# A change to a kernel

A Trainium2 kernel in raw Bass. Each change is traced through the code before it is run; then its result is given, and at the end why.

## The inputs

From the reference program:

~~~python
kernel_name = 'mk_prb_d1_jaxref_r4_b30741'
_drawn_inputs = setup_inputs
def setup_inputs(seed: int=0):
    np.random.seed(seed)
    _w = jnp.asarray
    def _L0_attn_setup():
        import jax, jax.numpy as jnp
        import numpy as np
        import math
        D_MODEL = 256
        NUM_HEADS = 16
        def alibi_slopes(num_heads):
            x = (2 ** 8) ** (1.0 / num_heads)
            return jnp.array([1.0 / x ** (i + 1) for i in range(num_heads)], dtype=jnp.float32)
        key = jax.random.key(seed)
        k1, k2 = jax.random.split(key)
        x = jax.random.normal(k1, (4, 512, D_MODEL), dtype=jnp.float32)
        W_kqv = jax.random.normal(k2, (3 * D_MODEL, D_MODEL), dtype=jnp.float32) * (1.0 / math.sqrt(D_MODEL))
        return {'x': x, 'W_kqv': W_kqv}
    _L0_attn_in = _L0_attn_setup()
    def _L0_ffn_setup():
        import jax, jax.numpy as jnp
        import numpy as np
        B, S, D = (1, 512, 256)
        E, K, F = (8, 2, 352)
        NS = 2
        SCALE = 2.5
        def _swiglu_mlp(x, wg, wu, wd):
            return jax.nn.silu(x @ wg) * (x @ wu) @ wd
        key = jax.random.key(seed)
        ks = jax.random.split(key, 8)
        s = 0.02
        return {'hidden_states': jax.random.normal(ks[0], (B, S, D), jnp.float32), 'gate_w': jax.random.normal(ks[1], (E, D), jnp.float32) * s, 'w_gate': jax.random.normal(ks[2], (E, D, F), jnp.float32) * s, 'w_up': jax.random.normal(ks[3], (E, D, F), jnp.float32) * s, 'w_down': jax.random.normal(ks[4], (E, F, D), jnp.float32) * s, 'sw_gate': jax.random.normal(ks[5], (D, F * NS), jnp.float32) * s, 'sw_up': jax.random.normal(ks[6], (D, F * NS), jnp.float32) * s, 'sw_down': jax.random.normal(ks[7], (F * NS, D), jnp.float32) * s}
    _L0_ffn_in = _L0_ffn_setup()
    _d = {'L0_attn_x': _L0_attn_in['x'], 'L0_attn_W_kqv': _L0_attn_in['W_kqv'], 'L0_ffn_gate_w': _L0_ffn_in['gate_w'], 'L0_ffn_w_gate': _L0_ffn_in['w_gate'], 'L0_ffn_w_up': _L0_ffn_in['w_up'], 'L0_ffn_w_down': _L0_ffn_in['w_down'], 'L0_ffn_sw_gate': _L0_ffn_in['sw_gate'], 'L0_ffn_sw_up': _L0_ffn_in['sw_up'], 'L0_ffn_sw_down': _L0_ffn_in['sw_down']}
    _x0 = _d['L0_attn_x']
    _d['L0_attn_x'] = jax.random.normal(jax.random.fold_in(jax.random.key(seed), 1), (8, 1024, 256), dtype=_x0.dtype)
    del _x0
    return _d
def setup_inputs(seed=0):
    import zlib
    import numpy as np
    out = dict(_drawn_inputs(seed))
    spreads = {}
    factors = {}
    for name, (base, spread) in spreads.items():
        noise = np.random.default_rng([zlib.crc32(name.encode()), seed]).standard_normal(out[name].shape)
        drawn = base * np.exp(spread * noise) if base else spread * noise
        out[name] = jnp.asarray(drawn.astype(out[name].dtype))
    for name, factor in factors.items():
        out[name] = (out[name] * factor).astype(out[name].dtype)
    return out
~~~

## The kernel

This version passes the check below. Parts that the changes do not touch are left out, as marked.

~~~python
from contextlib import ExitStack
import numpy as np
import concourse.bass as bass
from concourse import mybir
F32 = mybir.dt.float32
F32R = mybir.dt.float32r
I32 = mybir.dt.int32
ALU = mybir.AluOpType
ACT = mybir.ActivationFunctionType
AX = mybir.AxisListType
ds = bass.ds
P = 128
B, S, D = 8, 1024, 256
T = B * S
H, HD = 16, 16
E, F = 8, 352
NS = 2
EA = E + NS
KD = D // P
FC = [128, 128, 96]
NBLK = T // P
TT = 512
TB = TT // P
NT = T // TT
MOE_TILES = 2 * T // P + E
EPS = 1e-5
ROUTE_SCALE = 2.5
GU = 2 * F
DN = len(FC) * D
GROUPS = B * H // 4
GH = 4
HQ = S // 2
NK = S // P
QR = 4 * HD
S1_ROWS = QR + 2
S2_ROWS = QR + 3
def hold(eng, sem, value, passed):
    eng.wait_ge(sem, value).then_inc(passed, 1)
class Chain:
    def __init__(self, eng, sem, base=0, passed=None):
        self.eng, self.sem, self.base, self.passed, self.k = eng, sem, base, passed, 0
    def link(self, ins):
        ins.then_inc(self.sem, 1)
        self.k += 1
        if self.passed is None:
            self.eng.wait_ge(self.sem, self.base + self.k)
        else:
            hold(self.eng, self.sem, self.base + self.k, self.passed)
def steps(eng, n, unroll, emit, apart=1, lead=1):
    turns = (n - lead - apart) // unroll
    for j in range(lead):
        emit(j, j % unroll, j // unroll, j == 0, False)
    with eng.Fori(0, turns) as i:
        for u in range(lead, lead + unroll):
            emit(i * unroll + u, u % unroll, i + u // unroll, False, False)
    for j in range(lead + turns * unroll, n):
        emit(j, j % unroll, j // unroll, False, j == n - 1)
def build(nc, x, wqkv, gate_wt, w_gate, w_up, w_down, sw_gate, sw_up, sw_down, ident_in, tri_in, ali, out):
    with ExitStack() as kernel_ctx:
        def dram(name, shape, dt=F32):
            return nc.dram_tensor(name, shape, dt, kind="Internal").ap()
# ... lines 62 to 71 left out
        def sb(name, shape, dt=F32):
            return kernel_ctx.enter_context(nc.sbuf_tensor(name, shape, dt))
        keep = dict(
            ctx=kernel_ctx,
            ident=sb("ident", [P, P]),
            logits=sb("logits", [P, NBLK * E]),
            pick=sb("pick", [P, 2, NBLK]),
            slot=sb("slot", [P, 2, NBLK]),
            count=sb("count", [P, E]),
            em8=sb("em8", [P, E]),
        )
        with ExitStack() as early_ctx:
            def sb(name, shape, dt=F32):
                return early_ctx.enter_context(nc.sbuf_tensor(name, shape, dt))
            keep.update(
                gu32=sb("gu32", [P, KD, GU]), dn32=sb("dn32", [P, DN]),
                shared_gu=[sb(f"shared_gu_{h}", [P, KD * NS * GU], F32R) for h in ("hi", "lo")],
                shared_dn=[sb(f"shared_dn_{h}", [P, NS * DN], F32R) for h in ("hi", "lo")],
                slot_i=sb("slot_i", [P, 2, NBLK], I32),
                token=sb("token", [P, NBLK], I32),
            )
            project(nc, keep, scratch, x, wqkv, gate_wt, sw_gate, sw_up, sw_down, ident_in, tri_in, ali)
            experts(nc, keep, scratch, x, w_gate, w_up, w_down)
        attend(nc, keep, scratch, out)
def split_expert(pool, g, keep, gu, dn, n_all, e, done, count):
    gu32, dn32 = keep["gu32"], keep["dn32"]
    wg = [w[:].rearrange("p (k e f) -> p k e f", k=KD, e=n_all)[:, :, e] for w in gu]
    dv = [([w[0:r, e * DN + c0:e * DN + c1] for w in dn], dn32[0:r, c0:c1])
          for r, c0, c1 in ((P, 0, 2 * D), (FC[2], 2 * D, 3 * D))]
    g.tensor_copy(wg[0], gu32[:]).then_inc(done, 1)
    for (hi, lo), src in dv:
        g.tensor_copy(hi, src).then_inc(done, 1)
    pool.wait_ge(done, count + 3)
    g.tensor_tensor(wg[1], gu32[:], wg[0].bitcast(F32), ALU.subtract).then_inc(done, 1)
    for (hi, lo), src in dv:
        g.tensor_tensor(lo, src, hi.bitcast(F32), ALU.subtract).then_inc(done, 1)
    pool.wait_ge(done, count + 6)
def load_expert(eng, keep, g, u, d, landed):
    gu32, dn32 = keep["gu32"], keep["dn32"]
    eng.dma_start(gu32[:, :, 0:F], g.rearrange("(k p) f -> p k f", p=P)).then_inc(landed, 16)
    eng.dma_start(gu32[:, :, F:2 * F], u.rearrange("(k p) f -> p k f", p=P)).then_inc(landed, 16)
    eng.dma_start(dn32[:, 0:2 * D].rearrange("p (c d) -> p c d", c=2),
                  d[0:2 * P].rearrange("(c p) d -> p c d", p=P)).then_inc(landed, 16)
    eng.dma_start(dn32[0:FC[2], 2 * D:3 * D], d[2 * P:F]).then_inc(landed, 16)
def stage(nc, ctx, keep):
    def sb(name, shape, dt=F32):
        return ctx.enter_context(nc.sbuf_tensor(name, shape, dt))
    def ps(name, shape, dt=F32):
        return ctx.enter_context(nc.psum_tensor(name, shape, dt))
    def sem(name):
        return keep["ctx"].enter_context(nc.semaphore(name))
    return sb, ps, sem
def project(nc, keep, scratch, x, wqkv, gate_wt, sw_gate, sw_up, sw_down, ident_in, tri_in, ali):
    with ExitStack() as ctx:
        sb, ps, sem = stage(nc, ctx, keep)
        ident, logits, pick, slot, count, em8 = (keep[k] for k in ("ident", "logits", "pick", "slot", "count", "em8"))
        w32 = sb("w32", [P, KD, 3 * D])
        w_hi, w_lo = sb("w_hi", [P, KD, 3 * D], F32R), sb("w_lo", [P, KD, 3 * D], F32R)
        g32 = sb("g32", [P, KD, E])
        g_hi, g_lo = sb("g_hi", [P, KD, E], F32R), sb("g_lo", [P, KD, E], F32R)
        tri, ones = sb("tri", [P, P]), sb("ones", [P, P])
        x_sb = [sb(f"x{i}", [P, TB, D]) for i in range(2)]
        xn = [sb(f"xn{i}", [P, TB, D]) for i in range(2)]
# ... lines 135 to 137 left out
        v_out = [sb(f"v_out{i}", [P, TB, D]) for i in range(2)]
# ... lines 139 to 141 left out
        top, chosen = sb("top", [P, NBLK]), sb("chosen", [P, 2, NBLK, E])
        both, carry, run = (sb(n, [P, E, NBLK]) for n in ("both", "carry", "run"))
        region = sb("region", [P, E])
        zeros = cmp_a[:].rearrange("p n e -> p (n e)").bitcast(I32)
        p_xt = ps("p_xt", [P, KD, TT])
        p_qk = [ps(f"p_qk{i}", [P, TT]) for i in range(2)]
        p_v = ps("p_v", [P, TB, D])
        p_g = ps("p_g", [P, TT])
        names = ("w_in ali_st const_in iota_done x_in0 x_in1 ve_ready pow_ready xn_ready xt_ps xt_hi_ok xt_lo_ok "
                 "qk_ps qk_hi_ok qk_lo_ok v_ps v_ok g_ps g_read m_ready cnt_ps "
                 "passed xn_st0 xn_st1 qk_st0 qk_st1 v_st0 v_st1 zero_st dve_ln dve_sel dve_pro pool_pro "
                 "sw_in split")
        s = {n: sem("a_" + n) for n in names.split()}
        block = ctx.enter_context(nc.Block())
        @block.sync
        def _(sp):
            sp.dma_start(w32[:], wqkv.rearrange("(k p) n -> p k n", p=P)).then_inc(s["w_in"], 16)
            sp.dma_start(g32[:], gate_wt.rearrange("(k p) e -> p k e", p=P)).then_inc(s["w_in"], 16)
            sp.dma_start(ident[:], ident_in).then_inc(s["const_in"], 16)
            sp.dma_start(tri[:], tri_in).then_inc(s["const_in"], 16)
            sp.dma_start(scratch["ali"], ali).then_inc(s["ali_st"], 16)
            for i in range(2):
                sp.sem_inc(s[f"qk_st{i}"], 16)
                sp.sem_inc(s[f"v_st{i}"], 16)
            vr = scratch["v"].rearrange("(n b p) d -> n p b d", p=P, b=TB)
            def load_shared(i):
                cols = slice(i * F, (i + 1) * F)
                load_expert(sp, keep, sw_gate[:, cols], sw_up[:, cols], sw_down[cols], s["sw_in"])
            def tile(n, u, turn, first, last):
                pick_n = (lambda a, m: a[m]) if isinstance(n, int) else (
                    lambda a, m: a[ds(m, 1)].rearrange("o p b d -> p (o b) d"))
                if first:
                    load_shared(0)
                sp.wait_ge(s["qk_lo_ok"], 4 * n + 4)
                for hl in range(2):
                    sp.dma_start(scratch["qk"][hl].rearrange("(c p) t -> p c t", p=P)[:, :, ds(n * TT, TT)],
                                 qk_out[u][:, hl].bitcast(F32)).then_inc(s[f"qk_st{u}"], 16)
                sp.wait_ge(s["v_ok"], n + 1)
                sp.dma_start(pick_n(vr, n), v_out[u][:]).then_inc(s[f"v_st{u}"], 16)
            steps(sp, NT, 2, tile, apart=2)
            sp.wait_ge(s["split"], 6)
            load_shared(1)
            for i in range(2):
                sp.wait_ge(s[f"xn_st{i}"], 16 * (NT // 2))
                sp.wait_ge(s[f"qk_st{i}"], 32 * (NT // 2) + 16)
                sp.wait_ge(s[f"v_st{i}"], 16 * (NT // 2 + 1))
            sp.wait_ge(s["ali_st"], 16)
            sp.wait_ge(s["zero_st"], 16)
        @block.gpsimd
        def _(pool):
# ... lines 192 to 216 left out
            for n in range(2):
                power(n)
                store(n, n)
                load(n + 2, n)
            def tile(n, u, turn, first, last):
                if not (isinstance(n, int) and n + 2 >= NT):
                    power(n + 2)
                    store(n + 2, u)
                    if not (isinstance(n, int) and n + 4 >= NT):
                        load(n + 4, u)
            steps(pool, NT, 2, tile, apart=4)
            for i in range(NS):
                pool.wait_ge(s["sw_in"], 64 * (i + 1))
                split_expert(pool, g, keep, keep["shared_gu"], keep["shared_dn"], NS, i, s["split"], 6 * i)
        @block.vector
        def _(dve):
            v = nc.vector
            pro = Chain(dve, s["dve_pro"])
            dve.wait_ge(s["w_in"], 32)
            pro.link(v.tensor_copy(w_hi[:], w32[:]))
            pro.link(v.tensor_copy(g_hi[:], g32[:]))
            pro.link(v.tensor_tensor(w_lo[:], w32[:], w_hi[:].bitcast(F32), ALU.subtract))
            pro.link(v.tensor_tensor(g_lo[:], g32[:], g_hi[:].bitcast(F32), ALU.subtract))
            pro.link(v.memset(carry[:], 1.0))
            pro.link(v.memset(carry[:, :, 0:1], 0.0))
            dve.wait_ge(s["iota_done"], 5)
            LN_LINKS = 6
            def moments(n, u, turn):
                c = Chain(dve, s["dve_ln"], n * LN_LINKS, s["passed"])
                dve.wait_ge(s[f"x_in{u}"], 16 * (turn + 1))
                for b in range(TB):
                    last = v.bn_stats(stats[:, b], x_sb[u][:, b])
                c.link(last)
                for b in range(TB):
                    last = v.bn_aggr(mv[:, b], stats[:, b])
                c.link(last)
                v.tensor_scalar(ve[:], mv[:, :, 1], EPS, None, ALU.add).then_inc(s["ve_ready"], 1)
                return c
            def normalise(c, n, u, turn):
                dve.wait_ge(s["pow_ready"], n + 1)
                c.link(v.tensor_tensor(newt[:], root[:], root[:], ALU.mult))
                c.link(v.tensor_tensor(newt[:], newt[:], ve[:], ALU.mult))
                c.link(v.tensor_scalar(newt[:], newt[:], -0.5, 1.5, ALU.mult, ALU.add))
                c.link(v.tensor_tensor(newt[:], newt[:], root[:], ALU.mult))
                if not (isinstance(n, int) and n < 2):
                    dve.wait_ge(s[f"xn_st{u}"], 16 * turn)
                for b in range(TB):
                    last = v.tensor_scalar(xn[u][:, b], x_sb[u][:, b], mv[:, b, 0:1], newt[:, b:b + 1],
                                           ALU.subtract, ALU.mult)
                last.then_inc(s["xn_ready"], 1)
                assert c.k == LN_LINKS
            for n in range(2):
                normalise(moments(n, n, 0), n, n, 0)
            def split_x(n, u):
                dve.wait_ge(s["xt_hi_ok"], n + 1)
                v.tensor_tensor(xt_lo[u][:], p_xt[:], xt_hi[u][:].bitcast(F32), ALU.subtract).then_inc(s["xt_lo_ok"], 1)
            split_x(0, 0)
            def tile(n, u, turn, first, last):
                ahead = not (isinstance(n, int) and n + 2 >= NT)
                if ahead:
                    c = moments(n + 2, u, turn + 1)
                for chunk in range(4):
                    if chunk == 2:
                        if not last:
                            split_x(n + 1, 1 - u)
                        if ahead:
                            normalise(c, n + 2, u, turn + 1)
                    dve.wait_ge(s["qk_hi_ok"], 4 * n + (chunk + 1))
                    v.scalar_tensor_tensor(qk_out[u][:, 1, chunk], p_qk[chunk % 2][:], 1.0 if chunk < 2 else 1 / 16,
                                           qk_out[u][:, 0, chunk].bitcast(F32), ALU.mult,
                                           ALU.subtract).then_inc(s["qk_lo_ok"], 1)
                    if chunk == 1:
                        dve.wait_ge(s["g_ps"], n + 1)
                        v.tensor_copy(logits[:, ds(n * TB * E, TB * E)], p_g[:, 0:TB * E]).then_inc(s["g_read"], 1)
            steps(dve, NT, 2, tile, apart=2)
            c = Chain(dve, s["dve_sel"])
            dve.wait_ge(s["g_read"], NT)
            dve.wait_ge(s["zero_st"], 16)
            lg = logits[:].rearrange("p (n e) -> p n e", e=E)
            em = em8[:, None, :].to_broadcast([P, NBLK, E])
            wide = lambda a: a[:, :, None].to_broadcast([P, NBLK, E])
            def pick_top(src, k):
                c.link(v.tensor_reduce(top[:], src, AX.X, ALU.max))
                c.link(v.tensor_tensor(cmp_a[:], src, wide(top), ALU.is_equal))
# ... lines 301 to 322 left out
        def _(act):
            a = nc.scalar
            def split_x(n, u):
                act.wait_ge(s["xt_ps"], n + 1)
                a.copy(xt_hi[u][:], p_xt[:]).then_inc(s["xt_hi_ok"], 1)
            split_x(0, 0)
            def tile(n, u, turn, first, last):
                act.wait_ge(s[f"qk_st{u}"], 32 * turn + 16)
                for c in range(4):
                    if c == 2 and not last:
                        split_x(n + 1, 1 - u)
                    act.wait_ge(s["qk_ps"], 4 * n + (c + 1))
                    a.mul(qk_out[u][:, 0, c], p_qk[c % 2][:], 1.0 if c < 2 else 1 / 16).then_inc(s["qk_hi_ok"], 1)
                act.wait_ge(s[f"v_st{u}"], 16 * (turn + 1))
                act.wait_ge(s["v_ps"], n + 1)
                a.copy(v_out[u][:], p_v[:]).then_inc(s["v_ok"], 1)
            steps(act, NT, 2, tile)
        @block.tensor
        def _(pe):
            t = nc.tensor
            pe.wait_ge(s["const_in"], 32)
            pe.wait_ge(s["iota_done"], 5)
            pe.wait_ge(s["dve_pro"], 4)
            def turn_x(n, u):
                pe.wait_ge(s["xn_ready"], n + 1)
                for b in range(TB):
                    for k in range(KD):
                        last = t.transpose(p_xt[:, k, b * P:(b + 1) * P], xn[u][:, b, k * P:(k + 1) * P], ident[:])
                last.then_inc(s["xt_ps"], 1)
            turn_x(0, 0)
            def products(dst, lhs, rhs):
                n = 0
                for k in range(KD):
                    for a, b in ((0, 0), (0, 1), (1, 0)):
                        last = t.matmul(dst, lhs[a](k), rhs[b](k), start=(n == 0), stop=(n == 3 * KD - 1))
                        n += 1
                return last
            def tile(n, u, turn, first, last):
                pe.wait_ge(s["xt_lo_ok"], n + 1)
                xs = lambda b: [lambda k, w=w: w[u][:, k, b * P:(b + 1) * P] for w in (xt_hi, xt_lo)]
                if not first:
                    pe.wait_ge(s["g_read"], n)
                for b in range(TB):
                    ins = products(p_g[:, b * E:(b + 1) * E], xs(b), [lambda k, w=w: w[:, k] for w in (g_hi, g_lo)])
                ins.then_inc(s["g_ps"], 1)
                for c in range(4):
                    if c == 2 and not last:
                        turn_x(n + 1, 1 - u)
                    if not (first and c < 2):
                        pe.wait_ge(s["qk_lo_ok"], 4 * n + c - 1)
                    products(p_qk[c % 2][:], [lambda k, w=w: w[:, k, c * P:(c + 1) * P] for w in (w_hi, w_lo)],
                             [lambda k, w=w: w[u][:, k] for w in (xt_hi, xt_lo)]).then_inc(s["qk_ps"], 1)
                if not first:
                    pe.wait_ge(s["v_ok"], n)
                for b in range(TB):
                    ins = products(p_v[:, b], xs(b), [lambda k, w=w: w[:, k, 2 * D:3 * D] for w in (w_hi, w_lo)])
                ins.then_inc(s["v_ps"], 1)
            steps(pe, NT, 2, tile)
            pe.wait_ge(s["m_ready"], 1)
            chosen_by = both[:].rearrange("p e n -> p (e n)")
            t.matmul(p_qk[0][:], tri[:], chosen_by, start=True, stop=True)
            t.matmul(p_qk[1][:], ones[:], chosen_by, start=True, stop=True).then_inc(s["cnt_ps"], 1)
def experts(nc, keep, scratch, x, w_gate, w_up, w_down):
    with ExitStack() as ctx:
        sb, ps, sem = stage(nc, ctx, keep)
        ident, count = keep["ident"], keep["count"]
        wgu = [sb(f"wgu_{h}", [P, KD * E * GU], F32R) for h in ("hi", "lo")]
        wdn = [sb(f"wdn_{h}", [P, E * DN], F32R) for h in ("hi", "lo")]
        slot_c, token_c = sb("slot_c", [P, 2, TB], I32), sb("token_c", [P, TB], I32)
        XB = 4
        x_sb = [sb(f"xe{i}", [P, D]) for i in range(XB)]
        ids = [sb(f"ids{i}", [P, 1], I32) for i in range(XB)]
        xt = [[sb(f"xet_{h}{i}", [P, KD, P], F32R) for i in range(2)] for h in ("hi", "lo")]
        gated, h_sb = sb("gated", [P, F]), sb("h_sb", [P, F])
        ht = [[sb(f"ht_{h}{i}", [P, 3, P], F32R) for i in range(2)] for h in ("hi", "lo")]
        y_sb = [sb(f"y{i}", [P, D]) for i in range(XB)]
        tile_no, t_exp = gated[0:1, 0:MOE_TILES], gated[0:1, MOE_TILES:2 * MOE_TILES]
        t_cmp, t_blk = h_sb[0:1, P:P + MOE_TILES], sb("t_blk", [1, MOE_TILES])
        w_off_i, blk_i = sb("w_off_i", [1, 2, MOE_TILES], I32), sb("blk_i", [1, MOE_TILES], I32)
        nt_i, nt_f = sb("nt_i", [P, E], I32), sb("nt_f", [P, E])
        base, end, one8 = sb("base", [P, E]), sb("end", [P, E]), sb("one8", [P, E])
        adj = sb("adj", [P, E])
        yslot = h_sb[:, 0:2 * NBLK].rearrange("p (k n) -> p k n", k=2)
        keep_slot, pick = keep["slot"], keep["pick"]
        p_x = ps("pe_x", [P, KD, P])
        p_gate, p_up = ps("p_gate", [P, 512]), ps("p_up", [P, 512])
# ... lines 409 to 416 left out
        sh, rt = stream("sh", "r_in0 r_in1 r_in2 r_in3"), stream("rt", "id_in0 id_in1 id_in2 id_in3")
        def io(eng, q, n, src, dst, ids_of=None, residual=None):
            def load(j, u, free):
                if free is not None:
# ... lines 421 to 446 left out
            def store(j, u):
                eng.wait_ge(q["y_free"], j + 2)
                eng.dma_start(dst[ds(j * P, P)], y_sb[u][:]).then_inc(q[f"y_st{u}"], 16)
            steps(eng, n, XB, step, apart=XB - 1)
            store(n - 1, (n - 1) % XB)
            for i in range(XB):
                eng.wait_ge(q[f"y_st{i}"], 16 * (n // XB + 1))
        @block.gpsimd
        def _(pool):
            g = nc.gpsimd
            g.memset(one8[:], 1.0).then_inc(s["pool_pro"], 1)
            g.iota(tile_no, [[1, MOE_TILES]], base=0, channel_multiplier=0,
                   allow_small_or_imprecise_dtypes=True).then_inc(s["pool_pro"], 1)
            with pool.Fori(0, NT) as n:
                g.tensor_copy(slot_c[:], keep["slot_i"][:, :, ds(n * TB, TB)]).then_inc(s["copied"], 1)
                g.tensor_copy(token_c[:], keep["token"][:, ds(n * TB, TB)]).then_inc(s["copied"], 1)
                hold(pool, s["copied"], 2 * n + 2, s["passed"])
                for c in range(2):
                    for b in range(TB):
                        g.indirect_dma_start(
                            scratch["lists"], bass.IndirectOffsetOnAxis(slot_c[:, c, b:b + 1], 0),
                            token_c[:, b:b + 1], None).then_inc(s["scat"], 16)
                hold(pool, s["scat"], n * (16 * 2 * TB) + 16 * 2 * TB, s["passed"])
            for e in range(E):
                load_expert(pool, keep, w_gate[e], w_up[e], w_down[e], s["w_in"])
                pool.wait_ge(s["w_in"], 64 * (e + 1))
                split_expert(pool, g, keep, wgu, wdn, E, e, s["split"], 6 * e)
            def step(j, u, turn, first, last):
                hold(pool, rt[f"id_in{u}"], 16 * (turn + 1), s["passed"])
                g.indirect_dma_start(x_sb[u][:], None, scratch["xn"],
                                     bass.IndirectOffsetOnAxis(ids[u][:], 0)).then_inc(rt[f"x_in{u}"], 16)
            steps(pool, MOE_TILES, XB, step)
        def pe_stream(pe, q, n, subs, gu, dn, gu_off, dn_off):
            t = nc.tensor
            n_exp = NS if subs == NS else E
            def turn_x(j, u, turn):
                pe.wait_ge(q[f"x_in{u}"], 16 * (turn + 1))
                for k in range(KD):
                    last = t.transpose(p_x[:, k], x_sb[u][:, k * P:(k + 1) * P], ident[:])
                last.then_inc(q["xt_ps"], 1)
# ... lines 487 to 512 left out
            def step(j, u, turn, first, last):
                if first:
                    turn_x(0, 0, 0)
                for sub in range(subs):
                    job = subs * j + sub
                    off = gu_off(pe, j, sub)
                    if not (isinstance(job, int) and job < 2):
                        jd = j - (2 // subs)
                        down(jd, sub, job_parity(subs, u % 2, sub), dn_off(pe, jd, sub))
                    if not (first and sub == 0):
                        turn_h(job - 1)
                    if sub == 0:
                        pe.wait_ge(q["xt_lo"], j + 1)
# ... lines 526 to 540 left out
            def split_x(j, par):
                act.wait_ge(q["xt_ps"], j + 1)
                a.copy(xt[0][par][:], p_x[:]).then_inc(q["xt_hi"], 1)
# ... lines 544 to 558 left out
        def dve_stream(dve, q, n, subs):
            v = nc.vector
            def split_x(j, par):
                dve.wait_ge(q["xt_hi"], j + 1)
                v.tensor_tensor(xt[1][par][:], p_x[:], xt[0][par][:].bitcast(F32), ALU.subtract).then_inc(q["xt_lo"], 1)
            def finish(j, u, turn):
                dve.wait_ge(q["y_ps"], j + 1)
                if subs == NS:
                    dve.wait_ge(q[f"r_in{u}"], 16 * (turn + 1))
                    v.tensor_tensor(y_sb[u][:], p_y[:, 0:D], y_sb[u][:], ALU.add).then_inc(q["y_free"], 1)
                else:
                    dve.wait_ge(q[f"y_st{u}"], 16 * (turn + 1))
                    v.tensor_copy(y_sb[u][:], p_y[:, 0:D]).then_inc(q["y_free"], 1)
            dve.sem_inc(q["y_free"], 1)
            def step(j, u, turn, first, last):
                par = u % 2
                if first:
                    split_x(0, 0)
                for sub in range(subs):
                    job = subs * j + sub
                    if sub == 0 and not last:
                        split_x(j + 1, 1 - par)
                    dve.wait_ge(q["gated"], job + 1)
                    dve.wait_ge(q["up_ps"], job + 1)
                    v.tensor_tensor(h_sb[:], p_up[:, 0:F], gated[:], ALU.mult).then_inc(q["h_ok"], 1)
                    if sub == 0 and not first:
                        finish(j - 1, (u - 1) % XB, turn - (1 if u == 0 else 0))
                    dve.wait_ge(q["ht_hi"], job + 1)
                    jp = job_parity(subs, par, sub)
                    v.tensor_tensor(ht[1][jp][:, 0:2], p_h[:, 0:2], ht[0][jp][:, 0:2].bitcast(F32), ALU.subtract)
                    v.tensor_tensor(ht[1][jp][0:FC[2], 2], p_h[0:FC[2], 2], ht[0][jp][0:FC[2], 2].bitcast(F32),
                                    ALU.subtract).then_inc(q["ht_lo"], 1)
                if last:
                    finish(j, u, turn)
            steps(dve, n, XB, step)
        @block.sync
        def _(sp):
            io(sp, sh, NBLK, scratch["xn"], scratch["base"], None, x)
            sp.wait_ge(s["tiles_ready"], 1)
            sp.wait_ge(s["scat"], 16 * 2 * NBLK)
            io(sp, rt, MOE_TILES, scratch["lists"], scratch["yr"], blk_i)
        @block.vector
        def _(dve):
            v = nc.vector
            c = Chain(dve, s["tab"])
            dve.wait_ge(s["pool_pro"], 2)
            c.link(v.tensor_scalar(nt_f[:], count[:], float(P - 1), None, ALU.add))
            c.link(v.tensor_copy(nt_i[:], nt_f[:]))
            c.link(v.tensor_scalar(nt_i[:], nt_i[:], 7, None, ALU.arith_shift_right))
            c.link(v.tensor_copy(nt_f[:], nt_i[:]))
            c.link(v.tensor_tensor_scan(end[:], one8[:], nt_f[:], 0.0, ALU.mult, ALU.add))
            c.link(v.tensor_tensor(base[:], end[:], nt_f[:], ALU.subtract))
            c.link(v.tensor_scalar(t_exp, tile_no, end[0:1, 0:1], None, ALU.is_ge))
            for e in range(1, E - 1):
                c.link(v.scalar_tensor_tensor(t_exp, tile_no, end[0:1, e:e + 1], t_exp, ALU.is_ge, ALU.add))
            c.link(v.tensor_copy(t_blk[:], tile_no))
            for e in range(E):
                c.link(v.tensor_scalar(adj[:, e:e + 1], base[:, e:e + 1], -1.0, float(e * T // P), ALU.mult, ALU.add))
                c.link(v.tensor_scalar(t_cmp, t_exp, float(e), adj[0:1, e:e + 1], ALU.is_equal, ALU.mult))
                c.link(v.tensor_tensor(t_blk[:], t_blk[:], t_cmp, ALU.add))
            c.link(v.tensor_scalar(blk_i[:], t_blk[:], float(E * T // P - 1), None, ALU.min))
            c.link(v.tensor_scalar(w_off_i[:, 0], t_exp, float(GU), None, ALU.mult))
            c.link(v.tensor_scalar(w_off_i[:, 1], t_exp, float(DN), None, ALU.mult))
            c.link(v.tensor_copy(yslot, keep_slot[:]))
            for e in range(E):
                c.link(v.tensor_scalar(base[:, e:e + 1], adj[:, e:e + 1], float(-P), None, ALU.mult))
                for k in range(2):
                    c.link(v.tensor_scalar(keep_slot[:, k], pick[:, k], float(e - E), base[:, e:e + 1],
                                           ALU.is_equal, ALU.mult))
                    c.link(v.tensor_tensor(yslot[:, k], yslot[:, k], keep_slot[:, k], ALU.add))
            v.tensor_copy(keep_slot[:], yslot).then_inc(s["tiles_ready"], 1)
            dve_stream(dve, sh, NBLK, NS)
            dve_stream(dve, rt, MOE_TILES, 1)
        @block.scalar
        def _(act):
            act_stream(act, sh, NBLK, NS)
            act_stream(act, rt, MOE_TILES, 1)
        @block.tensor
        def _(pe):
            pe_stream(pe, sh, NBLK, NS, keep["shared_gu"], keep["shared_dn"],
                      lambda pe, j, sub: sub * GU, lambda pe, j, sub: sub * DN)
            pe.wait_ge(s["split"], 6 * E)
            pe.wait_ge(s["tiles_ready"], 1)
            def offset(row, most):
                return lambda pe, j, sub: pe.value_load(w_off_i[0:1, row, ds(j, 1)], min_val=0, max_val=most)
            pe_stream(pe, rt, MOE_TILES, 1, wgu, wdn, offset(0, (E - 1) * GU), offset(1, (E - 1) * DN))
def attend(nc, keep, scratch, out):
    with ExitStack() as ctx:
        sb, ps, sem = stage(nc, ctx, keep)
        ident, logits, pick, slot, em8 = (keep[k] for k in ("ident", "logits", "pick", "slot", "em8"))
        NB_OP = 3
# ... lines 650 to 679 left out
        UNITS = 2 * NK * GH
        HALF = UNITS // 2
        MAX_UNITS = 2 * GH * 4
        CHUNK = 4
        CHUNKS = MAX_UNITS // CHUNK
        AHEAD = [MAX_UNITS * (n + 1) // UNITS for n in range(UNITS)]
        TURN_AT = {2 * CHUNK * c + 14: c for c in range(CHUNKS - 1)}
        OWN_TURN = 6
        OUT_COPY, OUT_TURN = 2, 14
        V_SPREAD = 20
# ... lines 690 to 695 left out
        def ring2(g):
            return g * R2 + (CHUNKS - 1)
# ... lines 698 to 760 left out
        def _(pool):
# ... lines 762 to 772 left out
            CPB = 7
# ... lines 774 to 793 left out
            GB = H // GH
# ... lines 795 to 957 left out
            def products(g, u, half, kb, read):
                pe.wait_ge(s["s2_read"], read)
                if kb == 0:
                    pe.wait_ge(s["v_ok"], g + 1)
                    pe.wait_ge(s["o_ok"], g * 2 + (half + 1))
                for h in range(GH):
                    ins = t.matmul(p_o[32 * h:32 * h + 32], v_op[u][:, kb, h], probs[kb % 4][:, h],
                                   start=(kb == 0), stop=(kb == NK - 1))
                ins.then_inc(s["pv_done"], 1)
# ... lines 967 to 1020 left out
def kernel(L0_attn_x, L0_attn_W_kqv, L0_ffn_gate_w, L0_ffn_w_gate, L0_ffn_w_up, L0_ffn_w_down,
# ... lines 1022 to 1046 left out
    args = [nc.dram_tensor(f"in_{k}", a.shape, mybir.dt.from_np(a.dtype), kind="ExternalInput").ap()
            for k, a in arrays.items()]
    out = nc.dram_tensor("out_0", (T, D), F32, kind="ExternalOutput").ap()
# ... lines 1050 to 1053 left out
~~~

## The check

Each version is built for the chip and then run in the instruction-level simulator with its race detector on. The run must end, and the outputs must be finite and agree with the reference within bounds. A version can fail by a data race, a semaphore race, a deadlock, NaN or inf, wrong values, a read of memory that it has not written, or a refusal by the build. The simulator fills memory that was never written with NaN and refuses most reads of bytes that still belong to an earlier tile. The race detector takes semaphore waits and drains, with what follows from them, as order. Queue order serves between TensorE's matmuls and transposes, except in the row-tile case below; on another engine it does not order a compute instruction's write after an earlier compute instruction's read, whatever the distance. It also counts as data races, when nothing orders them, two engines on one PSUM bank and 32-partition quadrant, reads included; two matmuls from different row tiles of one tiling mode into one bank and quadrant; and two Pool instructions in which different Q7 cores both read or both write the same 16 partitions, the cores being counted from each operand's start partition. A wait on an engine's compute instruction covers its earlier compute instructions. Most reads of SBUF or PSUM bytes last written under another tensor's name are refused, padding included.

## Change 1, to the kernel above

~~~diff
--- before.py
+++ after.py
@@ -84,7 +84,7 @@
             def sb(name, shape, dt=F32):
                 return early_ctx.enter_context(nc.sbuf_tensor(name, shape, dt))
             keep.update(
-                gu32=sb("gu32", [P, KD, GU]), dn32=sb("dn32", [P, DN]),
+                staging=(sb("gu32", [P, KD, GU]), sb("dn32", [P, DN])),
                 shared_gu=[sb(f"shared_gu_{h}", [P, KD * NS * GU], F32R) for h in ("hi", "lo")],
                 shared_dn=[sb(f"shared_dn_{h}", [P, NS * DN], F32R) for h in ("hi", "lo")],
                 slot_i=sb("slot_i", [P, 2, NBLK], I32),
@@ -93,21 +93,13 @@
             project(nc, keep, scratch, x, wqkv, gate_wt, sw_gate, sw_up, sw_down, ident_in, tri_in, ali)
             experts(nc, keep, scratch, x, w_gate, w_up, w_down)
         attend(nc, keep, scratch, out)
-def split_expert(pool, g, keep, gu, dn, n_all, e, done, count):
-    gu32, dn32 = keep["gu32"], keep["dn32"]
+def expert_parts(staging, gu, dn, n_all, e):
+    gu32, dn32 = staging
     wg = [w[:].rearrange("p (k e f) -> p k e f", k=KD, e=n_all)[:, :, e] for w in gu]
-    dv = [([w[0:r, e * DN + c0:e * DN + c1] for w in dn], dn32[0:r, c0:c1])
-          for r, c0, c1 in ((P, 0, 2 * D), (FC[2], 2 * D, 3 * D))]
-    g.tensor_copy(wg[0], gu32[:]).then_inc(done, 1)
-    for (hi, lo), src in dv:
-        g.tensor_copy(hi, src).then_inc(done, 1)
-    pool.wait_ge(done, count + 3)
-    g.tensor_tensor(wg[1], gu32[:], wg[0].bitcast(F32), ALU.subtract).then_inc(done, 1)
-    for (hi, lo), src in dv:
-        g.tensor_tensor(lo, src, hi.bitcast(F32), ALU.subtract).then_inc(done, 1)
-    pool.wait_ge(done, count + 6)
-def load_expert(eng, keep, g, u, d, landed):
-    gu32, dn32 = keep["gu32"], keep["dn32"]
+    return [(gu32[:], *wg)] + [(dn32[0:r, c0:c1], *(w[0:r, e * DN + c0:e * DN + c1] for w in dn))
+                               for r, c0, c1 in ((P, 0, 2 * D), (FC[2], 2 * D, 3 * D))]
+def load_expert(eng, staging, g, u, d, landed):
+    gu32, dn32 = staging
     eng.dma_start(gu32[:, :, 0:F], g.rearrange("(k p) f -> p k f", p=P)).then_inc(landed, 16)
     eng.dma_start(gu32[:, :, F:2 * F], u.rearrange("(k p) f -> p k f", p=P)).then_inc(landed, 16)
     eng.dma_start(dn32[:, 0:2 * D].rearrange("p (c d) -> p c d", c=2),
@@ -125,10 +117,7 @@
     with ExitStack() as ctx:
         sb, ps, sem = stage(nc, ctx, keep)
         ident, logits, pick, slot, count, em8 = (keep[k] for k in ("ident", "logits", "pick", "slot", "count", "em8"))
-        w32 = sb("w32", [P, KD, 3 * D])
-        w_hi, w_lo = sb("w_hi", [P, KD, 3 * D], F32R), sb("w_lo", [P, KD, 3 * D], F32R)
-        g32 = sb("g32", [P, KD, E])
-        g_hi, g_lo = sb("g_hi", [P, KD, E], F32R), sb("g_lo", [P, KD, E], F32R)
+        w32, w_hi, w_lo = (sb(n, [P, KD, 3 * D + E], t) for n, t in (("w32", F32), ("w_hi", F32R), ("w_lo", F32R)))
         tri, ones = sb("tri", [P, P]), sb("ones", [P, P])
         x_sb = [sb(f"x{i}", [P, TB, D]) for i in range(2)]
         xn = [sb(f"xn{i}", [P, TB, D]) for i in range(2)]
@@ -142,21 +131,22 @@
         top, chosen = sb("top", [P, NBLK]), sb("chosen", [P, 2, NBLK, E])
         both, carry, run = (sb(n, [P, E, NBLK]) for n in ("both", "carry", "run"))
         region = sb("region", [P, E])
+        staging = [keep["staging"], (sb("gu32b", [P, KD, GU]), sb("dn32b", [P, DN]))]
+        parts = [expert_parts(staging[i], keep["shared_gu"], keep["shared_dn"], NS, i) for i in range(NS)]
         zeros = cmp_a[:].rearrange("p n e -> p (n e)").bitcast(I32)
         p_xt = ps("p_xt", [P, KD, TT])
         p_qk = [ps(f"p_qk{i}", [P, TT]) for i in range(2)]
-        p_v = ps("p_v", [P, TB, D])
-        p_g = ps("p_g", [P, TT])
+        p_v = ps("p_v", [P, TB, 512])
         names = ("w_in ali_st const_in iota_done x_in0 x_in1 ve_ready pow_ready xn_ready xt_ps xt_hi_ok xt_lo_ok "
-                 "qk_ps qk_hi_ok qk_lo_ok v_ps v_ok g_ps g_read m_ready cnt_ps "
+                 "qk_ps qk_hi_ok qk_lo_ok v_ps v_ok g_read m_ready cnt_ps "
                  "passed xn_st0 xn_st1 qk_st0 qk_st1 v_st0 v_st1 zero_st dve_ln dve_sel dve_pro pool_pro "
-                 "sw_in split")
+                 "sw_in split_hi split")
         s = {n: sem("a_" + n) for n in names.split()}
         block = ctx.enter_context(nc.Block())
         @block.sync
         def _(sp):
-            sp.dma_start(w32[:], wqkv.rearrange("(k p) n -> p k n", p=P)).then_inc(s["w_in"], 16)
-            sp.dma_start(g32[:], gate_wt.rearrange("(k p) e -> p k e", p=P)).then_inc(s["w_in"], 16)
+            sp.dma_start(w32[:, :, 0:3 * D], wqkv.rearrange("(k p) n -> p k n", p=P)).then_inc(s["w_in"], 16)
+            sp.dma_start(w32[:, :, 3 * D:], gate_wt.rearrange("(k p) e -> p k e", p=P)).then_inc(s["w_in"], 16)
             sp.dma_start(ident[:], ident_in).then_inc(s["const_in"], 16)
             sp.dma_start(tri[:], tri_in).then_inc(s["const_in"], 16)
             sp.dma_start(scratch["ali"], ali).then_inc(s["ali_st"], 16)
@@ -164,14 +154,13 @@
                 sp.sem_inc(s[f"qk_st{i}"], 16)
                 sp.sem_inc(s[f"v_st{i}"], 16)
             vr = scratch["v"].rearrange("(n b p) d -> n p b d", p=P, b=TB)
-            def load_shared(i):
-                cols = slice(i * F, (i + 1) * F)
-                load_expert(sp, keep, sw_gate[:, cols], sw_up[:, cols], sw_down[cols], s["sw_in"])
             def tile(n, u, turn, first, last):
                 pick_n = (lambda a, m: a[m]) if isinstance(n, int) else (
                     lambda a, m: a[ds(m, 1)].rearrange("o p b d -> p (o b) d"))
                 if first:
-                    load_shared(0)
+                    for i in range(NS):
+                        cols = slice(i * F, (i + 1) * F)
+                        load_expert(sp, staging[i], sw_gate[:, cols], sw_up[:, cols], sw_down[cols], s["sw_in"])
                 sp.wait_ge(s["qk_lo_ok"], 4 * n + 4)
                 for hl in range(2):
                     sp.dma_start(scratch["qk"][hl].rearrange("(c p) t -> p c t", p=P)[:, :, ds(n * TT, TT)],
@@ -179,8 +168,6 @@
                 sp.wait_ge(s["v_ok"], n + 1)
                 sp.dma_start(pick_n(vr, n), v_out[u][:]).then_inc(s[f"v_st{u}"], 16)
             steps(sp, NT, 2, tile, apart=2)
-            sp.wait_ge(s["split"], 6)
-            load_shared(1)
             for i in range(2):
                 sp.wait_ge(s[f"xn_st{i}"], 16 * (NT // 2))
                 sp.wait_ge(s[f"qk_st{i}"], 32 * (NT // 2) + 16)
@@ -225,21 +212,15 @@
                     if not (isinstance(n, int) and n + 4 >= NT):
                         load(n + 4, u)
             steps(pool, NT, 2, tile, apart=4)
+            pool.wait_ge(s["split_hi"], 3 * NS)
             for i in range(NS):
-                pool.wait_ge(s["sw_in"], 64 * (i + 1))
-                split_expert(pool, g, keep, keep["shared_gu"], keep["shared_dn"], NS, i, s["split"], 6 * i)
+                for src, hi, lo in parts[i]:
+                    g.tensor_tensor(lo, src, hi.bitcast(F32), ALU.subtract).then_inc(s["split"], 1)
+            pool.wait_ge(s["split"], 3 * NS)
         @block.vector
         def _(dve):
             v = nc.vector
             pro = Chain(dve, s["dve_pro"])
-            dve.wait_ge(s["w_in"], 32)
-            pro.link(v.tensor_copy(w_hi[:], w32[:]))
-            pro.link(v.tensor_copy(g_hi[:], g32[:]))
-            pro.link(v.tensor_tensor(w_lo[:], w32[:], w_hi[:].bitcast(F32), ALU.subtract))
-            pro.link(v.tensor_tensor(g_lo[:], g32[:], g_hi[:].bitcast(F32), ALU.subtract))
-            pro.link(v.memset(carry[:], 1.0))
-            pro.link(v.memset(carry[:, :, 0:1], 0.0))
-            dve.wait_ge(s["iota_done"], 5)
             LN_LINKS = 6
             def moments(n, u, turn):
                 c = Chain(dve, s["dve_ln"], n * LN_LINKS, s["passed"])
@@ -265,12 +246,15 @@
                                            ALU.subtract, ALU.mult)
                 last.then_inc(s["xn_ready"], 1)
                 assert c.k == LN_LINKS
-            for n in range(2):
-                normalise(moments(n, n, 0), n, n, 0)
+            normalise(moments(0, 0, 0), 0, 0, 0)
+            dve.wait_ge(s["w_in"], 32)
+            pro.link(v.tensor_copy(w_hi[:], w32[:]))
+            pro.link(v.tensor_tensor(w_lo[:], w32[:], w_hi[:].bitcast(F32), ALU.subtract))
             def split_x(n, u):
                 dve.wait_ge(s["xt_hi_ok"], n + 1)
                 v.tensor_tensor(xt_lo[u][:], p_xt[:], xt_hi[u][:].bitcast(F32), ALU.subtract).then_inc(s["xt_lo_ok"], 1)
             split_x(0, 0)
+            normalise(moments(1, 1, 0), 1, 1, 0)
             def tile(n, u, turn, first, last):
                 ahead = not (isinstance(n, int) and n + 2 >= NT)
                 if ahead:
@@ -285,11 +269,11 @@
                     v.scalar_tensor_tensor(qk_out[u][:, 1, chunk], p_qk[chunk % 2][:], 1.0 if chunk < 2 else 1 / 16,
                                            qk_out[u][:, 0, chunk].bitcast(F32), ALU.mult,
                                            ALU.subtract).then_inc(s["qk_lo_ok"], 1)
-                    if chunk == 1:
-                        dve.wait_ge(s["g_ps"], n + 1)
-                        v.tensor_copy(logits[:, ds(n * TB * E, TB * E)], p_g[:, 0:TB * E]).then_inc(s["g_read"], 1)
             steps(dve, NT, 2, tile, apart=2)
             c = Chain(dve, s["dve_sel"])
+            dve.wait_ge(s["iota_done"], 5)
+            c.link(v.memset(carry[:], 1.0))
+            c.link(v.memset(carry[:, :, 0:1], 0.0))
             dve.wait_ge(s["g_read"], NT)
             dve.wait_ge(s["zero_st"], 16)
             lg = logits[:].rearrange("p (n e) -> p n e", e=E)
@@ -335,14 +319,18 @@
                     a.mul(qk_out[u][:, 0, c], p_qk[c % 2][:], 1.0 if c < 2 else 1 / 16).then_inc(s["qk_hi_ok"], 1)
                 act.wait_ge(s[f"v_st{u}"], 16 * (turn + 1))
                 act.wait_ge(s["v_ps"], n + 1)
-                a.copy(v_out[u][:], p_v[:]).then_inc(s["v_ok"], 1)
-            steps(act, NT, 2, tile)
+                a.copy(v_out[u][:], p_v[:, :, 0:D]).then_inc(s["v_ok"], 1)
+                a.copy(logits[:, ds(n * TB * E, TB * E)].rearrange("p (b e) -> p b e", b=TB),
+                       p_v[:, :, D:D + E]).then_inc(s["g_read"], 1)
+                if isinstance(n, int) and n >= NT - NS - 1 and not last:
+                    act.wait_ge(s["sw_in"], 64 * NS)
+                    for src, hi, lo in parts[n - (NT - NS - 1)]:
+                        a.copy(hi, src).then_inc(s["split_hi"], 1)
+            steps(act, NT, 2, tile, apart=NS + 1)
         @block.tensor
         def _(pe):
             t = nc.tensor
             pe.wait_ge(s["const_in"], 32)
-            pe.wait_ge(s["iota_done"], 5)
-            pe.wait_ge(s["dve_pro"], 4)
             def turn_x(n, u):
                 pe.wait_ge(s["xn_ready"], n + 1)
                 for b in range(TB):
@@ -350,6 +338,7 @@
                         last = t.transpose(p_xt[:, k, b * P:(b + 1) * P], xn[u][:, b, k * P:(k + 1) * P], ident[:])
                 last.then_inc(s["xt_ps"], 1)
             turn_x(0, 0)
+            pe.wait_ge(s["dve_pro"], 2)
             def products(dst, lhs, rhs):
                 n = 0
                 for k in range(KD):
@@ -360,11 +349,6 @@
             def tile(n, u, turn, first, last):
                 pe.wait_ge(s["xt_lo_ok"], n + 1)
                 xs = lambda b: [lambda k, w=w: w[u][:, k, b * P:(b + 1) * P] for w in (xt_hi, xt_lo)]
-                if not first:
-                    pe.wait_ge(s["g_read"], n)
-                for b in range(TB):
-                    ins = products(p_g[:, b * E:(b + 1) * E], xs(b), [lambda k, w=w: w[:, k] for w in (g_hi, g_lo)])
-                ins.then_inc(s["g_ps"], 1)
                 for c in range(4):
                     if c == 2 and not last:
                         turn_x(n + 1, 1 - u)
@@ -374,18 +358,20 @@
                              [lambda k, w=w: w[u][:, k] for w in (xt_hi, xt_lo)]).then_inc(s["qk_ps"], 1)
                 if not first:
                     pe.wait_ge(s["v_ok"], n)
+                    pe.wait_ge(s["g_read"], n)
                 for b in range(TB):
-                    ins = products(p_v[:, b], xs(b), [lambda k, w=w: w[:, k, 2 * D:3 * D] for w in (w_hi, w_lo)])
+                    ins = products(p_v[:, b, 0:D + E], xs(b), [lambda k, w=w: w[:, k, 2 * D:] for w in (w_hi, w_lo)])
                 ins.then_inc(s["v_ps"], 1)
             steps(pe, NT, 2, tile)
             pe.wait_ge(s["m_ready"], 1)
+            pe.wait_ge(s["iota_done"], 5)
             chosen_by = both[:].rearrange("p e n -> p (e n)")
             t.matmul(p_qk[0][:], tri[:], chosen_by, start=True, stop=True)
             t.matmul(p_qk[1][:], ones[:], chosen_by, start=True, stop=True).then_inc(s["cnt_ps"], 1)
 def experts(nc, keep, scratch, x, w_gate, w_up, w_down):
     with ExitStack() as ctx:
         sb, ps, sem = stage(nc, ctx, keep)
-        ident, count = keep["ident"], keep["count"]
+        ident, count, em8 = keep["ident"], keep["count"], keep["em8"]
         wgu = [sb(f"wgu_{h}", [P, KD * E * GU], F32R) for h in ("hi", "lo")]
         wdn = [sb(f"wdn_{h}", [P, E * DN], F32R) for h in ("hi", "lo")]
         slot_c, token_c = sb("slot_c", [P, 2, TB], I32), sb("token_c", [P, TB], I32)
@@ -396,13 +382,14 @@
         gated, h_sb = sb("gated", [P, F]), sb("h_sb", [P, F])
         ht = [[sb(f"ht_{h}{i}", [P, 3, P], F32R) for i in range(2)] for h in ("hi", "lo")]
         y_sb = [sb(f"y{i}", [P, D]) for i in range(XB)]
-        tile_no, t_exp = gated[0:1, 0:MOE_TILES], gated[0:1, MOE_TILES:2 * MOE_TILES]
-        t_cmp, t_blk = h_sb[0:1, P:P + MOE_TILES], sb("t_blk", [1, MOE_TILES])
+        tile_no = sb("tile_no", [1, MOE_TILES])
+        stg = keep["staging"][1]
+        t_exp, t_cmp, t_blk = (stg[0:1, i * MOE_TILES:(i + 1) * MOE_TILES] for i in range(3))
         w_off_i, blk_i = sb("w_off_i", [1, 2, MOE_TILES], I32), sb("blk_i", [1, MOE_TILES], I32)
         nt_i, nt_f = sb("nt_i", [P, E], I32), sb("nt_f", [P, E])
         base, end, one8 = sb("base", [P, E]), sb("end", [P, E]), sb("one8", [P, E])
-        adj = sb("adj", [P, E])
-        yslot = h_sb[:, 0:2 * NBLK].rearrange("p (k n) -> p k n", k=2)
+        adj, back = sb("adj", [P, E]), sb("back", [P, E])
+        yslot = stg[:, 3 * MOE_TILES:3 * MOE_TILES + 2 * NBLK].rearrange("p (k n) -> p k n", k=2)
         keep_slot, pick = keep["slot"], keep["pick"]
         p_x = ps("pe_x", [P, KD, P])
         p_gate, p_up = ps("p_gate", [P, 512]), ps("p_up", [P, 512])
@@ -451,11 +438,32 @@
             store(n - 1, (n - 1) % XB)
             for i in range(XB):
                 eng.wait_ge(q[f"y_st{i}"], 16 * (n // XB + 1))
+        TILE_LINKS = 9
+        def tables(c):
+            g = nc.gpsimd
+            c.link(g.tensor_scalar(t_exp, tile_no[:], end[0:1, 0:1], None, ALU.is_ge))
+            for e in range(1, E - 1):
+                c.link(g.tensor_scalar(t_cmp, tile_no[:], end[0:1, e:e + 1], None, ALU.is_ge))
+                c.link(g.tensor_tensor(t_exp, t_exp, t_cmp, ALU.add))
+            c.link(g.tensor_copy(t_blk, tile_no[:]))
+            for e in range(E):
+                c.link(g.tensor_scalar(t_cmp, t_exp, float(e), adj[0:1, e:e + 1], ALU.is_equal, ALU.mult))
+                c.link(g.tensor_tensor(t_blk, t_blk, t_cmp, ALU.add))
+            c.link(g.tensor_scalar(blk_i[:], t_blk, float(E * T // P - 1), None, ALU.min))
+            c.link(g.tensor_scalar(w_off_i[:, 0], t_exp, float(GU), None, ALU.mult))
+            c.link(g.tensor_scalar(w_off_i[:, 1], t_exp, float(DN), None, ALU.mult))
+            c.link(g.tensor_copy(yslot, keep_slot[:]))
+            for e in range(E):
+                for k in range(2):
+                    c.link(g.tensor_scalar(keep_slot[:, k], pick[:, k], float(e - E), back[:, e:e + 1],
+                                           ALU.is_equal, ALU.mult))
+                    c.link(g.tensor_tensor(yslot[:, k], yslot[:, k], keep_slot[:, k], ALU.add))
+            g.tensor_copy(keep_slot[:], yslot).then_inc(s["tiles_ready"], 1)
         @block.gpsimd
         def _(pool):
             g = nc.gpsimd
             g.memset(one8[:], 1.0).then_inc(s["pool_pro"], 1)
-            g.iota(tile_no, [[1, MOE_TILES]], base=0, channel_multiplier=0,
+            g.iota(tile_no[:], [[1, MOE_TILES]], base=0, channel_multiplier=0,
                    allow_small_or_imprecise_dtypes=True).then_inc(s["pool_pro"], 1)
             with pool.Fori(0, NT) as n:
                 g.tensor_copy(slot_c[:], keep["slot_i"][:, :, ds(n * TB, TB)]).then_inc(s["copied"], 1)
@@ -468,9 +476,16 @@
                             token_c[:, b:b + 1], None).then_inc(s["scat"], 16)
                 hold(pool, s["scat"], n * (16 * 2 * TB) + 16 * 2 * TB, s["passed"])
             for e in range(E):
-                load_expert(pool, keep, w_gate[e], w_up[e], w_down[e], s["w_in"])
+                load_expert(pool, keep["staging"], w_gate[e], w_up[e], w_down[e], s["w_in"])
                 pool.wait_ge(s["w_in"], 64 * (e + 1))
-                split_expert(pool, g, keep, wgu, wdn, E, e, s["split"], 6 * e)
+                parts = expert_parts(keep["staging"], wgu, wdn, E, e)
+                for src, hi, lo in parts:
+                    g.tensor_copy(hi, src).then_inc(s["split"], 1)
+                pool.wait_ge(s["split"], 6 * e + 3)
+                for src, hi, lo in parts:
+                    g.tensor_tensor(lo, src, hi.bitcast(F32), ALU.subtract).then_inc(s["split"], 1)
+                pool.wait_ge(s["split"], 6 * e + 6)
+            tables(Chain(pool, s["tab"], TILE_LINKS, s["passed"]))
             def step(j, u, turn, first, last):
                 hold(pool, rt[f"id_in{u}"], 16 * (turn + 1), s["passed"])
                 g.indirect_dma_start(x_sb[u][:], None, scratch["xn"],
@@ -515,10 +530,10 @@
                     turn_x(0, 0, 0)
                 for sub in range(subs):
                     job = subs * j + sub
-                    off = gu_off(pe, j, sub)
                     if not (isinstance(job, int) and job < 2):
                         jd = j - (2 // subs)
                         down(jd, sub, job_parity(subs, u % 2, sub), dn_off(pe, jd, sub))
+                    off = gu_off(pe, j, sub)
                     if not (first and sub == 0):
                         turn_h(job - 1)
                     if sub == 0:
@@ -608,25 +623,10 @@
             c.link(v.tensor_copy(nt_f[:], nt_i[:]))
             c.link(v.tensor_tensor_scan(end[:], one8[:], nt_f[:], 0.0, ALU.mult, ALU.add))
             c.link(v.tensor_tensor(base[:], end[:], nt_f[:], ALU.subtract))
-            c.link(v.tensor_scalar(t_exp, tile_no, end[0:1, 0:1], None, ALU.is_ge))
-            for e in range(1, E - 1):
-                c.link(v.scalar_tensor_tensor(t_exp, tile_no, end[0:1, e:e + 1], t_exp, ALU.is_ge, ALU.add))
-            c.link(v.tensor_copy(t_blk[:], tile_no))
-            for e in range(E):
-                c.link(v.tensor_scalar(adj[:, e:e + 1], base[:, e:e + 1], -1.0, float(e * T // P), ALU.mult, ALU.add))
-                c.link(v.tensor_scalar(t_cmp, t_exp, float(e), adj[0:1, e:e + 1], ALU.is_equal, ALU.mult))
-                c.link(v.tensor_tensor(t_blk[:], t_blk[:], t_cmp, ALU.add))
-            c.link(v.tensor_scalar(blk_i[:], t_blk[:], float(E * T // P - 1), None, ALU.min))
-            c.link(v.tensor_scalar(w_off_i[:, 0], t_exp, float(GU), None, ALU.mult))
-            c.link(v.tensor_scalar(w_off_i[:, 1], t_exp, float(DN), None, ALU.mult))
-            c.link(v.tensor_copy(yslot, keep_slot[:]))
-            for e in range(E):
-                c.link(v.tensor_scalar(base[:, e:e + 1], adj[:, e:e + 1], float(-P), None, ALU.mult))
-                for k in range(2):
-                    c.link(v.tensor_scalar(keep_slot[:, k], pick[:, k], float(e - E), base[:, e:e + 1],
-                                           ALU.is_equal, ALU.mult))
-                    c.link(v.tensor_tensor(yslot[:, k], yslot[:, k], keep_slot[:, k], ALU.add))
-            v.tensor_copy(keep_slot[:], yslot).then_inc(s["tiles_ready"], 1)
+            c.link(v.tensor_scalar(adj[:], em8[:], float(T // P), float(T // P * E), ALU.mult, ALU.add))
+            c.link(v.tensor_tensor(adj[:], adj[:], base[:], ALU.subtract))
+            c.link(v.tensor_scalar(back[:], adj[:], float(-P), None, ALU.mult))
+            assert c.k == TILE_LINKS
             dve_stream(dve, sh, NBLK, NS)
             dve_stream(dve, rt, MOE_TILES, 1)
         @block.scalar
~~~

### Trace

1. The hunks, in the diff's order.
   - `keep`: `gu32` and `dn32` become the tuple `staging`.
   - `split_expert` is replaced by `expert_parts`; `load_expert` takes `staging`.
   - `project` tensors: the gate weights become 8 more columns of `w32`, `w_hi`, `w_lo`. `gu32b`, `dn32b` and `parts` are new. `p_g` goes and `p_v` becomes `[P, TB, 512]`. Semaphore `g_ps` goes and `split_hi` arrives.
   - SP: both shared experts load in the first tile; the late load and its `split` wait go.
   - Pool: only the subtractions stay, behind `split_hi`.
   - DVE: the weight split moves after `normalise` 0; the `carry` memsets and `iota_done` wait move to the selection; the `logits` copy goes.
   - ACT: copies `logits` from `p_v` and does the high halves in tiles 13 and 14.
   - PE: the gate products merge into the value products, and waits move.
   - `experts`: `tile_no` and `back` are new; `t_exp`, `t_cmp`, `t_blk` and `yslot` lie in `dn32`. `tables` runs on Pool instead of DVE. In `pe_stream`, `off` is taken after `down`.

2. PSUM in `project`. `p_xt` is 2 × 512 fp32, two banks; `p_qk` takes two; `p_v` takes 4 × 2 KiB, four banks. The sum is eight. `p_v[:, b, 0:D + E]` is 264 columns inside one bank, and the right operand `w[:, k, 2 * D:]` is 776 − 512 = 264. One group per bank means one group's `start` cannot clear another's bits.

3. Could PE overwrite `p_v` while ACT reads it? For tile 1, PE waits `v_ok` ≥ 1 and `g_read` ≥ 1, one per ACT copy of tile 0. For tile 15 both waits are 15. Reads are covered. DVE reads `logits` only after `g_read` ≥ 16, so all sixteen writes precede it.

4. Could the moved weight split deadlock the start? DVE does `normalise` 0, which raises `xn_ready` to 1; PE, behind `const_in` ≥ 32, transposes tile 0 and raises `xt_ps`; ACT copies and raises `xt_hi_ok`. DVE meanwhile finishes two `pro` links, then `split_x(0, 0)` needs `xt_hi_ok` ≥ 1. PE then waits `dve_pro` ≥ 2, exactly the two links printed. `moments(1, 1, 0)` comes after and needs nothing from PE. Its `bn_aggr` rewrites `mv`, read by `normalise` 0, but only after `c.link` on the `bn_stats`; that wait covers the earlier DVE instructions. No cycle shows. The body of `power` is left out.

5. Shared experts. Eight DMAs of 16 give `sw_in` = 128; ACT waits `64 * NS` = 128. `steps(act, NT, 2, tile, apart=3)` gives (16 − 1 − 3) // 2 = 6 turns, tiles 1 to 12, so 13, 14 and 15 are Python integers. `n >= 13 and not last` holds for 13 and 14: `parts[0]`, `parts[1]`. Six increments reach `split_hi` = 6, which Pool awaits before reading sources and high halves. All six subtractions finish behind `split` ≥ 6. The 96-row part is written and read on the same 96 rows.

6. The moved `iota_done` wait. DVE takes it before the `carry` memsets, and PE takes it before `tri` and `ones` are used. Part of the Pool prologue that raises it is left out, so its contents are not judged.

7. Space. `gu32b` and `dn32b` add 5632 + 3072 bytes to `project`, whose total cannot be formed from the printed lines. `experts` trades `t_blk` for an equal `tile_no` and adds only `back`.

8. The scratch in `dn32`. `MOE_TILES` = 2 × 8192 / 128 + 8 = 136. The rows use columns 0 to 408 and `yslot` 408 to 536, within 768. `tables` comes after `split` ≥ 48, so expert 7's reads of `dn32` are complete, and each scratch row is written before it is read. The name stays `dn32`. `tile_no` no longer shares `gated`, and it is written by Pool's iota.

9. Values. `adj = em8 * 64 + 512 - base`; `em8` compares as e − E elsewhere (`float(e - E)`), giving 64e − base, as before. `back` is −128 times that. The two-step `is_ge` and add equals the former fused one.

10. What orders Pool's `tables` after DVE's nine links? DVE's links count: add, copy, shift, copy, scan, `base`, `adj`, `adj`, `back`: nine, matching `TILE_LINKS`. Pool's call is `tables(Chain(pool, s["tab"], TILE_LINKS, s["passed"]))`. `Chain.__init__` only stores fields. `link` receives an instruction already issued, then does `hold(self.eng, self.sem, self.base + self.k, ...)`. So the first instruction, `g.tensor_scalar(t_exp, tile_no[:], end[0:1, 0:1], None, ALU.is_ge)`, is issued before any wait on `tab`; only afterwards comes the wait for 9 + 1 = 10.

11. Could an earlier Pool wait carry that order? The Pool block is printed in full: its waits are on `copied`, `scat`, `w_in` and `split`. The first and last are raised by Pool instructions, the others by DMAs that Pool itself issues. None depends on DVE in this block. `pool_pro` runs the other way, Pool to DVE. The eight expert loads make Pool late in practice, but elapsed time is not an order; the Trainium skill's architecture page says that engines run in parallel and synchronise only through semaphores. Thus DVE's scan writing `end` and Pool's first read of `end` are unordered.

12. What follows in the same place? Later reads of `end`, `adj` and `back` come after `tab` ≥ 10, which needs all nine DVE increments plus Pool's one. They are ordered. The first Pool increment is itself unordered with DVE's waits for 1 to 9: in principle it could stand in for a missing DVE increment, a semaphore race as well. That increment lands when the instruction completes, after it has read `end`.

13. The rest of the order. SP and PE wait `tiles_ready`, raised by Pool's last copy, before `blk_i` and `w_off_i` are used. Pool's `step` loop begins after `tables`, so no cycle with SP's `rt` stream shows. Moving `off` behind `down` alters only when a register is loaded; parts of `pe_stream` are left out.

14. Weighing. The `project` changes close on the printed counts. The unguarded first read of `end` in `tables` is a fault on every schedule in terms of ordering, even though the values would probably arrive in time. The semaphore race on `tab` accompanies it but comes at that instruction's completion, so the data race ranks first. The forecast is a failure by a data race on `end`, between DVE's scan and Pool's first comparison.

Verdict before the run: it fails with a data race (chance of passing: 5 in 100).

### Result

The version failed with a data race.

~~~text
RaceCondition: Single-core race (core 0)
READ(end) without proper synchronization with prior op WRITE(end) which is DVE instruction #383, but this READ is only synchronized with DVE instructions through #378.
Prior Instruction I-1758 : DVE TensorScalarPtr wait:S[e_tab]>=4 out=[dt.float32@end_set:[[8, 128], [1, 8]]] in=[dt.float32@one8_set:[[8, 128], [1, 8]], 0, dt.float32@nt_f_set:[[8, 128], [1, 8]]] op0=AluOpType.mult reverse0=False op1=AluOpType.add reverse1=False apply_transpose=False is_tensor_scalar_addr=False is_scalar_tensor_tensor=True is_tensor_tensor_scan=True negate_second_output=False  update:S[e_tab]++1
Current Instruction I-1229 :  PL TensorScalarPtr wait:S[e_split]>=48 out=[dt.float32@dn32_set:[[768, 1], [1, 136]]] in=[dt.float32@tile_no_set:[[136, 1], [1, 136]], dt.float32@end_set:[[8, 1], [1, 1]]] op0=AluOpType.is_ge reverse0=False op1=AluOpType.bypass reverse1=False apply_transpose=False is_tensor_scalar_addr=False is_scalar_tensor_tensor=False is_tensor_tensor_scan=False negate_second_output=False  update:S[e_tab]++1
~~~

## Trying a fix

Step 10 of the trace found this fault. The READ(end) is Pool's first `is_ge` in `tables`, I-1229, which waits only for `e_split` >= 48; the WRITE(end) is DVE's scan, I-1758. Pool needs `tab` >= `TILE_LINKS` before `tables` issues anything.

~~~diff
--- before.py
+++ after.py
@@ -486,4 +486,5 @@
                     g.tensor_tensor(lo, src, hi.bitcast(F32), ALU.subtract).then_inc(s["split"], 1)
                 pool.wait_ge(s["split"], 6 * e + 6)
+            hold(pool, s["tab"], TILE_LINKS, s["passed"])
             tables(Chain(pool, s["tab"], TILE_LINKS, s["passed"]))
             def step(j, u, turn, first, last):
~~~

The new wait needs all nine DVE increments of `tab`, so `end`, `adj` and `back` are written before Pool reads them. Pool's own increments then come after those nine, which also removes the semaphore race. DVE's nine links need only `pool_pro` >= 2, raised at Pool's start, so no cycle arises. The iota's write of `tile_no` is ordered through the same chain. The remaining risk is a later fault that this one hid, in `tables` or the left-out lines. Chance of passing: 90 in 100.

The patched version passed the check.

The run confirms that the patched version passes the simulator's check; it was not run on a chip. The patch cures the fault. It gives up only the unordered overlap of Pool's first comparison with DVE's nine links, and keeps `tables` on Pool. `end` alone would need five increments, but nine also put Pool's own increments of `tab` after all of DVE's. The hold could equally stand as the first line of `tables`.

## Why change 1 failed

The deciding rule, that engines synchronise only through semaphores, is from the Trainium skill's architecture page, which calls unsynchronised access a real hazard. Before the change `t_exp` was computed on DVE in the same chain, so the scan's own wait stood before the first read of its output. A chip could read a stale `end` and build wrong tables, though Pool's eight expert loads make that unlikely; not run.

The trace in hindsight. The forecast was right, by the real cause, and step 10 decided it.

Step 11 is incomplete in "its waits are on `copied`, `scat`, `w_in` and `split`": the block also holds on `rt[f"id_in{u}"]`, but after `tables`, so the finding stands.

Step 12's second fault, the early Pool increment of `tab`, was not reported. The patched version lacks it, since Pool waits for nine before its first increment.

The passing run settles steps 4 and 6 for the simulator; both rested partly on left-out lines. Step 9 says that `em8` compares as e − E, but the printed `float(e - E)` is compared with `pick`; the content of `em8` was an inference.

To carry over. When part of a linked chain moves to another engine, check what that engine waits for before its first instruction: a base count in a helper that waits after each instruction does not guard the first read.
